# A change to a kernel

A Trainium2 kernel in Tile. Each change is traced through the code before it is run; then its result is given, and at the end why.

## The inputs

The reference program's inputs, by name, type and shape:

~~~text
L0_attn_x: float32 [4, 512, 256]
L0_attn_norm1_w: float32 [256]
L0_attn_wq: float32 [256, 128]
L0_attn_wk: float32 [256, 128]
L0_attn_wv: float32 [256, 256]
L0_attn_w_ig: float32 [256, 8]
L0_attn_b_ig: float32 [8]
L0_attn_w_fg: float32 [256, 8]
L0_attn_b_fg: float32 [8]
L0_attn_w_og: float32 [256, 256]
L0_attn_mh_w: float32 [256]
L0_attn_w_out: float32 [256, 256]
L0_attn_norm2_w: float32 [256]
L0_attn_w_gate: float32 [256, 1024]
L0_attn_w_up: float32 [256, 1024]
L0_attn_w_down: float32 [1024, 256]
L0_ffn_Wg: float32 [704, 256]
L0_ffn_Wu: float32 [704, 256]
L0_ffn_Wd: float32 [256, 704]
L0_ffn_Wr: float32 [8, 256]
L0_ffn_Ag: float32 [8, 16, 256]
L0_ffn_Bg: float32 [8, 704, 16]
L0_ffn_Au: float32 [8, 16, 256]
L0_ffn_Bu: float32 [8, 704, 16]
L0_ffn_Ad: float32 [8, 16, 704]
L0_ffn_Bd: float32 [8, 256, 16]
L1_attn_weight_qkv: float32 [768, 256]
L1_attn_weight_out: float32 [256, 256]
L1_ffn_w_gate: float32 [256, 1024]
L1_ffn_w_up: float32 [256, 1024]
L1_ffn_w_down: float32 [1024, 256]
~~~

## The kernel

This version passes the check below. Parts that the changes do not touch are left out, as marked.

~~~python
from contextlib import ExitStack
import concourse.bass as bass
import concourse.tile as tile
from concourse import mybir
from concourse.masks import make_identity
from concourse._compat import with_exitstack
F32 = mybir.dt.float32
AF = mybir.ActivationFunctionType
ALU = mybir.AluOpType
AX = mybir.AxisListType
P = 128
B, S, D = 4, 512, 256
NJ = S // P
KD = D // P
H, DQK, DV = 8, 16, 32
FF, NF = 1024, 1024 // P
DFF = 704
FCH = [(c * P, min(P, DFF - c * P)) for c in range((DFF + P - 1) // P)]
NFC = len(FCH)
E, R, K_TOP = 8, 16, 2
CAP = 15.0
LORA_SCALE = 2.0
AH, ADH = 16, 16
LOWEST = -3.0e38
FAR = 3.0e4
@with_exitstack
def layers_kernel(ctx: ExitStack, tc: tile.TileContext, io: dict, out: bass.AP):
    nc = tc.nc
    x_d = io["x"]
    const = ctx.enter_context(tc.tile_pool(name="const", bufs=1))
    wts = ctx.enter_context(tc.tile_pool(name="wts", bufs=1))
    xres = ctx.enter_context(tc.tile_pool(name="xres", bufs=1))
    dram = ctx.enter_context(tc.tile_pool(name="dram", bufs=2, space=bass.MemoryType.DRAM))
    psum = ctx.enter_context(tc.tile_pool(name="psum", bufs=1, space=bass.MemoryType.PSUM))
    count = [0]
    def new(pool, shape, tag, bufs=None, dtype=F32):
        count[0] += 1
        kw = {} if bufs is None else {"bufs": bufs}
        return pool.tile(shape, dtype, tag=tag, name=f"{tag}_{count[0]}", **kw)
    def mm_ps(name):
        count[0] += 1
        return psum.tile([P, 512], F32, tag="mm", bufs=7, name=f"{name}_{count[0]}")
    def acc_ps():
        return new(psum, [P, 512], "acc", 1)
    class InOrder:
        def __init__(self, engine):
            self.engine = engine
        def __getattr__(self, name):
            f = getattr(self.engine, name)
            def run(*args, **kw):
                return tc.keep_in_program_order(f(*args, **kw))
            return run
    pe, dve, act, pool = (InOrder(e) for e in (nc.tensor, nc.vector, nc.scalar, nc.gpsimd))
    class Flow:
        def __init__(self):
            self.now, self.streams = 0.0, []
        def add(self, gen, wait=0.0):
            self.streams.append([self.now + wait, gen])
        def step(self, s):
            wait = next(s[1], None)
            if wait is None:
                self.streams.remove(s)
            else:
                s[0] = self.now + wait
        def catch_up(self):
            while True:
                due = [s for s in self.streams if s[0] <= self.now]
                if not due:
                    return
                self.step(min(due, key=lambda s: s[0]))
        def until(self, done):
            while not done():
                s = min(self.streams, key=lambda s: s[0])
                self.now = max(self.now, s[0])
                self.step(s)
    flow = Flow()
    def mm(out, lhsT, rhs, start, stop, at_once=1):
        n = 1
        for m in out.shape[1:]:
            n *= m
        flow.now += 2 * max(0.107, n * 0.00084) / at_once
        pe.matmul(out, lhsT, rhs, start=start, stop=stop)
    def transpose(out, in_, eye):
        flow.now += 0.11
        pe.transpose(out, in_, eye)
    def load(t, src):
        nc.sync.dma_start(out=t, in_=src)
        return t
    def weight(name, n, tag=None, width=None):
        d = io[name]
        kk = d.shape[0] // P
        t = new(wts, [P, width or kk * n], tag or name)[:, 0 : kk * n].rearrange(
            "p (k n) -> p k n", n=n)
        return load(t, d.rearrange("(k p) n -> p k n", p=P))
    def column(name):
        t = new(const, [P, KD], name)
        return load(t, io[name].rearrange("(k p) -> p k", p=P))
    x_sb = []
    def load_x(j):
        t = new(xres, [P, B, D], f"x{j}")
        x_sb.append(load(t, x_d[:, j * P : (j + 1) * P, :].rearrange("b p d -> p b d")))
    load_x(0)
    norm1_c = column("norm1_w")
# ... lines 104 to 117 left out
    wguT = new(wts, [P, 2, KD, DFF], "wguT")
    for n, name in enumerate(("WgT", "WuT")):
        load(wguT[:, n, :, :], io[name].rearrange("(k p) n -> p k n", p=P))
    lora = new(wts, [P, 2 * DFF + NFC * E * R], "lora")
# ... lines 122 to 135 left out
    w_down = weight("w_down", D)
    for j in range(2, NJ):
        load_x(j)
    ident = new(const, [P, P], "ident")
    make_identity(nc, ident)
    ones = new(const, [B * H, P], "ones")
    nc.gpsimd.memset(ones, 1.0)
    mhalf = new(const, [P, B * H], "mhalf")
    nc.gpsimd.memset(mhalf, -0.5)
    parity = new(const, [P, 2], "parity")
    nc.vector.tensor_reduce(
        parity, ident.rearrange("p (a b c) -> p b a c", a=4, b=2, c=16), AX.XY, ALU.add
    )
    nc.vector.tensor_scalar_mul(parity, parity, DQK**-0.5)
    before = new(const, [P, E, E], "before")
    nc.gpsimd.memset(before, 1.0)
    nc.gpsimd.affine_select(
        out=before, in_=before, pattern=[[1, E], [-1, E]], compare_op=ALU.is_gt,
        fill=0.0, base=0, channel_multiplier=0,
    )
    late = new(const, [P, P], "late")
    nc.gpsimd.memset(late, 0.0)
    nc.gpsimd.affine_select(
        out=late, in_=late, pattern=[[1, P]], compare_op=ALU.is_ge, fill=FAR, base=0,
        channel_multiplier=-1)
    own_head = new(const, [P, H, DV + 1], "own_head")
    nc.gpsimd.memset(own_head, 1.0)
    for base, step in ((0, -DQK), (DQK - 1, DQK)):
        nc.gpsimd.affine_select(
            out=own_head, in_=own_head, pattern=[[step, H], [0, DV + 1]], compare_op=ALU.is_ge,
            fill=0.0, base=base, channel_multiplier=1 if step < 0 else -1)
    def inv_sqrt(o, i):
        n = i.shape[1]
        pool.tensor_tensor(out=o, in0=i, in1=mhalf[:, 0:n], op=ALU.pow)
    def layernorm(pool, x, xn):
        stats = new(pool, [P, NJ, 6], "stats", 2)
        mv = new(pool, [P, NJ, 2], "mv", 2)
        rstd = new(pool, [P, NJ], "rstd", 2)
        for j in range(NJ):
            dve.bn_stats(stats[:, j, :], x[:, j, :])
            dve.bn_aggr(mv[:, j, :], stats[:, j, :])
        dve.tensor_scalar(rstd, mv[:, :, 1], 1e-5, None, ALU.add)
        inv_sqrt(rstd, rstd)
        for j in range(NJ):
            dve.tensor_scalar(
                xn[:, j, :], x[:, j, :], mv[:, j, 0:1], rstd[:, j : j + 1], ALU.subtract, ALU.mult
            )
        return mv, rstd
    def transposed(src, dst, k, scale=None):
        pt = mm_ps("pt")
        for i in range(B):
            transpose(pt[:, i * P : (i + 1) * P], src(i, k), ident)
        if scale is None:
            act.copy(dst[:, k, :], pt)
        else:
            act.mul(dst[:, k, :], pt, scale[:, k : k + 1])
    def project(ps, w, xT, lo, n):
        for k in range(KD):
            mm(ps[0:n, :], w[:, k, lo : lo + n], xT[:, k, :], start=(k == 0), stop=(k == KD - 1))
    with ExitStack() as l0:
        wk0 = l0.enter_context(tc.tile_pool(name="l0", bufs=1))
        sm = l0.enter_context(tc.tile_pool(name="l0s", bufs=1))
        HB = H * B
        W = H * (DV + 1)
        def tmp():
            return new(wk0, [P, 512], "tmp", 7)
        def cols_of(i):
            return slice(i * P, (i + 1) * P)
        def by_head(t):
            return t.rearrange("p (h d) -> p h d", h=H)
        carry = {}
        state = [new(wk0, [P, H, DV + 1], f"state{b}") for b in range(B)]
        xns, rrs, xnTs, h2Ts, routes = {}, {}, {}, {}, {}
        attended, routed, mixed, added, passed = set(), set(), set(), set(), {-1}
        def front(j):
            xn = new(wk0, [P, B, D], "xn", 2)
            mv, rstd = layernorm(sm, x_sb[j], xn)
            rr = new(sm, [P, B], "rr", 2)
            dve.tensor_tensor(rr, rstd, rstd, ALU.mult)
            dve.tensor_tensor(rr, rr, mv[:, :, 1], ALU.mult)
            dve.tensor_scalar(rr, rr, 1e-6, None, ALU.add)
            inv_sqrt(rr, rr)
            yield 6
            xnT = new(wk0, [P, KD, S], "xnT", 2)
            for k in range(KD):
                transposed(lambda i, k: xn[:, i, k * P : (k + 1) * P], xnT, k)
                yield 0
            xns[j], rrs[j], xnTs[j] = xn, rr, xnT
            yield 3
            lg = mm_ps("lg")
            for b in range(B):
                for k in range(KD):
                    mm(lg[:, b * E : (b + 1) * E], xnT[:, k, cols_of(b)], wrT[:, k, :],
                       start=(k == 0), stop=(k == KD - 1))
            yield 1
            pr = new(sm, [P, B, E], "pr")
            dve.tensor_copy(pr, lg[:, 0 : B * E].rearrange("p (b e) -> p b e", e=E))
            st = new(sm, [P, B], "pst")
            dve.tensor_reduce(st, pr, AX.X, ALU.max)
            dve.tensor_tensor(pr, pr, st.unsqueeze(2).to_broadcast([P, B, E]), ALU.subtract)
            act.activation(pr, pr, AF.Exp)
            yield 3
            dve.tensor_reduce(st, pr, AX.X, ALU.add)
            dve.reciprocal(st, st)
            dve.tensor_tensor(pr, pr, st.unsqueeze(2).to_broadcast([P, B, E]), ALU.mult)
            own = pr.unsqueeze(3).to_broadcast([P, B, E, E])
            other = pr.unsqueeze(2).to_broadcast([P, B, E, E])
            gt, eq = (tmp()[:, 0 : B * E * E].rearrange("p (b e f) -> p b e f", e=E, f=E)
                      for _ in range(2))
            dve.tensor_tensor(gt, other, own, ALU.is_gt)
            dve.tensor_tensor(eq, other, own, ALU.is_equal)
            dve.tensor_tensor(
                eq, eq, before.unsqueeze(1).to_broadcast([P, B, E, E]), ALU.mult)
            dve.tensor_tensor(gt, gt, eq, ALU.add)
            rank = new(sm, [P, B, E], "rank")
            dve.tensor_reduce(rank, gt, AX.X, ALU.add)
            routes[j] = pr, rank
            routed.add(j)
        def mlstm(j):
            xn, rr, xb = xns[j], rrs[j], x_sb[j]
            first, last = j == 0, j == NJ - 1
            hin = new(wk0, [P, B, D], "normed")
            for i in range(B):
                act.mul(hin[:, i, :], xn[:, i, :], rr[:, i : i + 1])
            yield 2.5
            hinT = new(wk0, [P, KD, S], "featT", 2)
            for k in range(KD):
                transposed(lambda i, k: hin[:, i, k * P : (k + 1) * P], hinT, k, norm1_c)
                yield 0
            yield 2.5
            va = new(wk0, [P, B, H, DV + 1], "va")
            pool.memset(va[:, :, :, DV : DV + 1], 1.0)
            gz = new(sm, [P, B, 2 * H], "gz")
            for b in range(B):
                vp = mm_ps("vp")
                for k in range(KD):
                    mm(vp[:, 0 : D + 2 * H], hinT[:, k, cols_of(b)], wvg[:, k, :],
                       start=(k == 0), stop=(k == KD - 1))
                dve.tensor_tensor(gz[:, b, :], vp[:, D : D + 2 * H], gate_b, ALU.add)
                act.copy(va[:, b, :, 0:DV], by_head(vp[:, 0:D]))
                yield 0
            act.activation(gz, gz, AF.Tanh, scale=1.0 / CAP)
            fa = new(sm, [P, B, H], "fa")
            act.activation(fa, gz[:, :, H : 2 * H], AF.Abs, scale=CAP)
            fu = new(sm, [P, B, H], "fu")
            act.activation(fu, fa, AF.Exp, scale=-1.0)
            q_ps = mm_ps("q_ps")
            project(q_ps, wq, hinT, 0, P)
            qm = new(wk0, [P, 2, S], "qm")
            for s in range(2):
                dve.tensor_scalar_mul(qm[:, s, :], q_ps, parity[:, s : s + 1])
            while j - 1 not in passed:
                yield 0.5
            if not first:
                qs = new(wk0, [P, S], "qs")
                act.mul(qs, q_ps, DQK**-0.5)
            yield 0
            k_ps = mm_ps("k_ps")
            project(k_ps, wk, hinT, 0, P)
            kT = new(wk0, [P, S], "kT")
            act.copy(kT, k_ps)
            yield 1
            lg = new(sm, [P, 2, H, B], "lg")
            lf = lg[:, 0, :, :].rearrange("p h b -> p b h")
            dve.tensor_scalar_mul(
                lg[:, 1, :, :].rearrange("p h b -> p b h"), gz[:, :, 0:H], CAP)
            fz = new(sm, [P, B, H], "fz")
            dve.tensor_scalar(fz, fu, 2.0, None, ALU.add)
            dve.reciprocal(fz, fz)
            dve.tensor_tensor(fz, fz, fu, ALU.mult)
            fz2 = new(sm, [P, B, H], "fz2")
            dve.tensor_tensor(fz2, fz, fz, ALU.mult)
            fp = new(sm, [P, B, H], "fp")
            dve.tensor_scalar_mul(fp, fz2, 1.0 / 17.0)
            for n in range(15, 1, -2):
# ... lines 311 to 314 left out
            yield 0.8
            hr = new(wk0, [P, B, H, DV + 1], "hr")
            if not first:
                for b in range(B):
                    h_ps = mm_ps("h_ps")
                    mm(h_ps[:, 0:W], qs[:, cols_of(b)], state[b].rearrange("p h d -> p (h d)"),
                       start=True, stop=True)
                    act.copy(hr[:, b, :, :], by_head(h_ps[:, 0:W]))
            yield 1.5
            r_ps = mm_ps("r_ps")
            for n in range(2):
                transpose(
                    r_ps[0:HB, n * P : (n + 1) * P], lg[:, n, :, :].rearrange("p h b -> p (h b)"),
                    ident)
            f_row = new(sm, [HB, P], "f_row", 2)
            dve.tensor_tensor_scan(
                f_row, ones[:, 0:1].to_broadcast([HB, P]), r_ps[0:HB, 0:P],
                0.0 if first else carry["F"], ALU.mult, ALU.add)
            g_row = new(sm, [HB, P], "g_row")
            dve.tensor_tensor(g_row, r_ps[0:HB, P : 2 * P], f_row, ALU.subtract)
            m_row = new(sm, [HB, P], "m_row", 2)
            dve.tensor_tensor_scan(
                m_row, g_row, g_row, LOWEST if first else carry["M"], ALU.max, ALU.max)
            fm_row = new(sm, [HB, P], "fm_row")
            dve.tensor_tensor(fm_row, f_row, m_row, ALU.add)
            carry["F"], carry["M"] = f_row[:, P - 1 : P], m_row[:, P - 1 : P]
            if not last:
                m_end = new(sm, [HB, HB], "m_end")
                dve.tensor_scalar_mul(m_end, ident[0:HB, 0:HB], carry["M"])
            m_dram = new(dram, [HB, P], "m_dram")
            nc.sync.dma_start(out=m_dram, in_=m_row)
            by_parity = m_dram.rearrange("(r s b) t -> s r (b t)", s=2, b=B)
            ct = []
            for s in range(2):
                t = new(wk0, [P, H // 2, S], "ct", 2)
                nc.sync.dma_start(out=t, in_=by_parity[s].partition_broadcast(P))
                ct.append(t)
            yield 3
            t_ps = mm_ps("t_ps")
# ... lines 354 to 375 left out
                dve.tensor_tensor(dec[:, sub_n, :, :], carry["all"], m_all, ALU.subtract)
# ... lines 377 to 379 left out
            def spread_dec(n, b):
                return dec[:, n, :, b : b + 1].to_broadcast([P, H, DV + 1])
# ... lines 382 to 503 left out
                yp = mm_ps("yp")
# ... lines 505 to 531 left out
            h2Ts[j] = h2T
        def add_down(xb, bp, terms):
            yp = mm_ps("yp")
            for i in range(2):
                for n, (a, lo, w) in enumerate(terms):
                    mm(yp[:, i * D : (i + 1) * D], a[:, lo + i * P : lo + (i + 1) * P], w,
                       start=(n == 0), stop=(n == len(terms) - 1))
                    if n % 4 == 3:
                        yield 0
            xv = xb[:, bp : bp + 2, :].rearrange("p b d -> p (b d)")
            dve.tensor_tensor(xv, yp, xv, ALU.add)
        def mlp(j):
            h2T, xb = h2Ts[j], x_sb[j]
            aT = []
            for f in range(NF):
                gp, up = mm_ps("gp"), mm_ps("up")
                project(gp, w_gate, h2T, f * P, P)
                sl = tmp()
                act.activation(sl, gp, AF.Silu)
                yield
                project(up, w_up, h2T, f * P, P)
                aT.append(new(wk0, [P, S], "hid", 10))
                dve.tensor_tensor(aT[f], up, sl, ALU.mult)
                yield
            def down():
                for bp in range(0, B, 2):
                    yield from add_down(
                        xb, bp, [(aT[f], bp * P, w_down[:, f, :]) for f in range(NF)])
                added.add(j)
            flow.add(down(), 2.0)
        def experts(j):
            T = S // 2
            xnT, xb = xnTs[j], x_sb[j]
            pr, rank = routes[j]
            def spread(src):
                t = tmp().rearrange("p (b e r) -> p b e r", e=E, r=R)
                pool.tensor_copy(t, src.unsqueeze(3).to_broadcast([P, B, E, R]))
                yield
                ps = mm_ps("spread")
                for b in range(B):
                    transpose(
                        ps[:, cols_of(b)], t[:, b, :, :].rearrange("p e r -> p (e r)"), ident)
                return ps
            def base_of(half, c):
                f0, n = FCH[c]
                ps = mm_ps("base_ps")
                for m in range(2):
                    for k in range(KD):
                        mm(ps[0:n, m * T : (m + 1) * T], wguT[:, m, k, f0 : f0 + n],
                           xnT[:, k, half * T : (half + 1) * T], start=(k == 0),
                           stop=(k == KD - 1))
                base = new(wk0, [P, 2, T], "base", 2)
                act.copy(base[0:n, :, :], ps[0:n, :].rearrange("p (m t) -> p m t", m=2))
                return base
            low = []
            for n, w in enumerate((agT, auT)):
                lp = mm_ps("lp")
                project(lp, w, xnT, 0, P)
                t = tmp()
                act.mul(t, lp, LORA_SCALE)
                low.append(t)
                yield
            rank_ps = yield from spread(rank)
            rankT = new(wk0, [P, S], "rankT")
            act.copy(rankT, rank_ps)
            bases = [base_of(0, 0)]
            yield
            w_ps = yield from spread(pr)
            wT = new(wk0, [P, S], "wT")
            act.mul(wT, w_ps, LORA_SCALE)
            for n in range(2):
                own = new(wk0, [P, K_TOP, S], f"low{n}")
                for s in range(K_TOP):
                    dve.scalar_tensor_tensor(
                        own[:, s, :], rankT, float(s), low[n], ALU.is_equal, ALU.mult)
                low[n] = own
            def slots(t):
                return t.rearrange("p (s n) -> p s n", s=K_TOP)
            order = [(half, c) for half in range(2) for c in range(NFC)]
            ended = set()
            def project_down(dps, c, he):
                n = FCH[c][1]
                mm(dps, adT[0:n, c, :], he[0:n, :], start=(c == 0), stop=(c == NFC - 1))
            def finish(half, dps, pending, hb):
                here = slice(half * T, (half + 1) * T)
# ... lines 617 to 625 left out
                dve.tensor_tensor(t, dps, t, ALU.mult)
                dw = new(wk0, [P, T], "dw", 1)
                dve.tensor_tensor(dw, slots(t)[:, 0, :], slots(t)[:, 1, :], ALU.add)
                ended.add(half)
                yield 2
                terms = [(hb[c // 2][0:n, c % 2, :], 0, wdT[0:n, c, :])
                         for c, (_, n) in enumerate(FCH)]
                yield from add_down(xb, 2 * half, [*terms, (dw, 0, bdT)])
                if half == 1:
                    mixed.add(j)
            for i, (half, c) in enumerate(order):
                here = slice(half * T, (half + 1) * T)
                f0, n = FCH[c]
                if c == 0:
                    hb, pending = [], []
                base = bases.pop(0)
                if i + 1 < len(order):
                    bases.append(base_of(*order[i + 1]))
                    yield
                both = []
                for m, w in enumerate((bgT, buT)):
                    ps = mm_ps("delta")
                    mm(slots(ps)[0:n, :, :], w[:, f0 : f0 + n], low[m][:, :, here],
                       start=True, stop=True)
                    t = tmp()
                    dve.tensor_tensor(
                        slots(t)[0:n, :, :], slots(ps)[0:n, :, :],
                        base[0:n, m : m + 1, :].to_broadcast([n, K_TOP, T]), ALU.add)
                    both.append(t)
                    if m == 0:
                        act.activation(t[0:n, :], t[0:n, :], AF.Silu)
                    yield
                sl = new(wk0, [P, T], "sl", 2)
                act.activation(sl[0:n, :], base[0:n, 0, :], AF.Silu)
                if c % 2 == 0:
                    hb.append(new(wk0, [P, 2, T], "hid", 10))
                pool.tensor_tensor(
                    out=hb[c // 2][0:n, c % 2, :], in0=sl[0:n, :], in1=base[0:n, 1, :], op=ALU.mult)
                g, u = both
                pool.tensor_tensor(out=u[0:n, :], in0=u[0:n, :], in1=g[0:n, :], op=ALU.mult)
                pending.append((c, u))
                if len(pending) > 2:
                    if c == 2:
                        flow.until(lambda: half == 0 or 0 in ended)
                        dps = acc_ps()
                    project_down(dps, *pending.pop(0))
                    yield
                if c == NFC - 1:
                    flow.add(finish(half, dps, pending, hb))
                    yield
        def main():
            for j in range(NJ):
                flow.until(lambda: j in routed and (j == 0 or j - 1 in mixed))
                if j + 1 < NJ:
                    flow.add(following(j + 1))
                yield from experts(j)
                if j > 0:
                    flow.until(lambda: j - 1 in attended)
                    yield from mlp(j - 1)
            flow.until(lambda: NJ - 1 in attended)
            yield from mlp(NJ - 1)
        def following(j):
            yield 30
            while j >= 2 and j - 2 not in attended:
                yield 0.5
            yield from front(j)
        def attention_of_all():
            for j in range(NJ):
                while j not in xnTs or (j >= 2 and j - 2 not in added):
                    yield 0.5
                yield from mlstm(j)
                attended.add(j)
        flow.add(front(0))
        flow.add(attention_of_all())
        for _ in main():
            flow.catch_up()
        flow.until(lambda: not flow.streams)
    pe, dve, act, pool = nc.tensor, nc.vector, nc.scalar, nc.gpsimd
    qkvT = weight("qkvT", 3 * D, "WdT")
    f_gate = weight("f_gate", FF, "wguT", 4 * DFF)
    f_up = weight("f_up", FF, "lora", 2 * DFF + NFC * E * R)
    f_down = weight("f_down", D, "w_gate")
    aoT = weight("aoT", D, "w_out")
    with ExitStack() as l1:
        wk1 = l1.enter_context(tc.tile_pool(name="l1", bufs=2))
        sm = l1.enter_context(tc.tile_pool(name="l1s", bufs=2))
        def tmp1(tag, bufs):
            return new(wk1, [P, 512], tag, bufs)
        def attention(xT):
            q = new(wk1, [P, B, D], "q", 1)
            k = new(wk1, [P, B, D], "k", 1)
            v = new(wk1, [P, B, D], "v", 1)
            for l in range(B):
                qk_ps, v_ps = mm_ps("qk_ps"), mm_ps("v_ps")
                for ps, lo, n in ((qk_ps, 0, 2 * D), (v_ps, 2 * D, D)):
                    for kk in range(KD):
                        mm(ps[:, 0:n], xT[:, kk, l * P : (l + 1) * P], qkvT[:, kk, lo : lo + n],
                           start=(kk == 0), stop=(kk == KD - 1))
                nc.scalar.mul(q[:, l, :], qk_ps[:, 0:D], ADH**-0.5)
                nc.scalar.copy(k[:, l, :], qk_ps[:, D : 2 * D])
                nc.vector.tensor_copy(v[:, l, :], v_ps[:, 0:D])
            sc = new(sm, [P, B, B, AH], "sc")
            nc.gpsimd.memset(sc, LOWEST)
            for l in range(B):
                pd = new(wk1, [P, B, D], "pd")
                m = l + 1
                nc.gpsimd.tensor_tensor(
                    out=pd[:, 0:m, :], in0=k[:, 0:m, :],
                    in1=q[:, l : l + 1, :].to_broadcast([P, m, D]), op=ALU.mult)
                nc.vector.tensor_reduce(
                    sc[:, l, 0:m, :], pd[:, 0:m, :].rearrange("p m (h d) -> p m h d", d=ADH),
                    AX.X, ALU.add)
            st = new(sm, [P, B, AH], "st")
            by_m = sc.rearrange("p l m h -> p l h m")
            nc.vector.tensor_reduce(st, by_m, AX.X, ALU.max)
            stb = st.unsqueeze(2).to_broadcast([P, B, B, AH])
            nc.vector.tensor_tensor(sc, sc, stb, ALU.subtract)
            nc.scalar.activation(sc, sc, AF.Exp)
            nc.vector.tensor_reduce(st, by_m, AX.X, ALU.add)
            nc.vector.reciprocal(st, st)
            nc.vector.tensor_tensor(sc, sc, stb, ALU.mult)
            o = new(wk1, [P, B, D], "o", 1)
            for l in range(B):
                m = l + 1
                pd = new(wk1, [P, B, D], "pd")
                nc.gpsimd.tensor_tensor(
                    out=pd[:, 0:m, :].rearrange("p m (h d) -> p (m h) d", d=ADH),
                    in0=v[:, 0:m, :].rearrange("p m (h d) -> p (m h) d", d=ADH),
                    in1=sc[:, l, 0:m, :].rearrange("p m h -> p (m h)").unsqueeze(2).to_broadcast(
                        [P, m * AH, ADH]),
                    op=ALU.mult)
                nc.vector.tensor_reduce(
                    o[:, l, :], pd[:, 0:m, :].rearrange("p m c -> p c m"), AX.X, ALU.add)
            return o
        def sparsified(hs, aT, f0):
            a = []
            for t in hs:
                m = tmp1("abs", 5)
                nc.scalar.activation(m, t, AF.Abs)
                a.append(m)
            def flag(i, j, op=ALU.is_ge):
                t = tmp1("flag", 8)
                nc.vector.tensor_tensor(t, a[i], a[j], op)
                return t
            def total(x, y):
                t = tmp1("sum", 4)
                nc.gpsimd.tensor_tensor(out=t, in0=x, in1=y, op=ALU.add)
                return t
            c01, c02, d30 = flag(0, 1), flag(0, 2), flag(3, 0, ALU.is_gt)
            c12, c13, c23 = flag(1, 2), flag(1, 3), flag(2, 3)
            t0, t1, t2, t3 = total(c01, c02), total(c12, c13), total(c02, c12), total(c13, c23)
            nc.vector.scalar_tensor_tensor(t0, t0, -1.0, d30, ALU.add, ALU.is_ge)
            nc.vector.scalar_tensor_tensor(t1, t1, -1.0, c01, ALU.add, ALU.is_ge)
            nc.vector.tensor_tensor(t2, t2, c23, ALU.is_le)
            nc.vector.tensor_tensor(t3, t3, d30, ALU.is_le)
            for n, (keep, t) in enumerate(zip((t0, t1, t2, t3), hs)):
                nc.gpsimd.tensor_tensor(out=aT[:, f0 + n, :], in0=keep, in1=t, op=ALU.mult)
        for j in range(NJ):
            xt = x_sb[j]
            xn = new(wk1, [P, B, D], "xn", 1)
            layernorm(sm, xt, xn)
            xT = new(wk1, [P, KD, S], "xT")
            for k in range(KD):
                transposed(lambda l, k: xn[:, l, k * P : (k + 1) * P], xT, k)
            o = attention(xT)
            aT = new(wk1, [P, NF, S], "aT", 1)
            for f0 in range(0, NF, 4):
                hs = []
                for f in range(f0, f0 + 4):
                    gp, up = mm_ps("gp"), mm_ps("up")
                    project(gp, f_gate, xT, f * P, P)
                    project(up, f_up, xT, f * P, P)
                    t = tmp1("h", 6)
                    nc.scalar.activation(t, gp, AF.Silu)
                    nc.vector.tensor_tensor(t, up, t, ALU.mult)
                    hs.append(t)
                sparsified(hs, aT, f0)
            oT = new(wk1, [P, KD, S], "oT", 1)
            for k in range(KD):
                transposed(lambda l, k: o[:, l, k * P : (k + 1) * P], oT, k)
            terms = [(oT[:, k, :], aoT[:, k, :]) for k in range(KD)]
            terms += [(aT[:, f, :], f_down[:, f, :]) for f in range(NF)]
            for lp in range(0, B, 2):
                yp = mm_ps("yp")
                for l in (lp, lp + 1):
                    for n, (a, w) in enumerate(terms):
                        mm(yp[:, (l - lp) * D : (l - lp + 1) * D], a[:, l * P : (l + 1) * P], w,
                           start=(n == 0), stop=(n == len(terms) - 1))
                xv = xt[:, lp : lp + 2, :].rearrange("p l d -> p (l d)")
                nc.vector.tensor_tensor(xv, yp, xv, ALU.add)
            nc.sync.dma_start(
                out=out[:, j * P : (j + 1) * P, :].rearrange("l p d -> p l d"), in_=xt)
def kernel(**inputs):
    import numpy as np
    import concourse.bacc as bacc
    from concourse.bass_utils import run_bass_kernel_spmd
    a = {k: np.asarray(v) for k, v in inputs.items()}
    att, ffn = "L0_attn_", "L0_ffn_"
    laid = {"x": a[att + "x"]}
    for n in ("norm1_w", "wq", "wk", "wv", "w_ig", "b_ig", "w_fg", "b_fg", "w_og", "mh_w",
              "w_out", "norm2_w", "w_gate", "w_up", "w_down"):
        laid[n] = a[att + n]
    for n in ("Wg", "Wu", "Wd", "Wr"):
        laid[n + "T"] = a[ffn + n].T
    for n in ("Ag", "Au", "Ad"):
        laid[n + "T"] = a[ffn + n].reshape(E * R, -1).T
    for n in ("Bg", "Bu", "Bd"):
        laid[n + "T"] = a[ffn + n].transpose(0, 2, 1).reshape(E * R, -1)
    laid["qkvT"] = a["L1_attn_weight_qkv"].T
    laid["aoT"] = a["L1_attn_weight_out"].T
    for n in ("gate", "up"):
        w = a["L1_ffn_w_" + n].reshape(D, FF // 512, P, 4)
        laid["f_" + n] = w.transpose(0, 1, 3, 2).reshape(D, FF)
    w = a["L1_ffn_w_down"].reshape(FF // 512, P, 4, D)
    laid["f_down"] = w.transpose(0, 2, 1, 3).reshape(FF, D)
    nc = bacc.Bacc("TRN2", target_bir_lowering=False, num_devices=1)
    arrays, io = {}, {}
    for n, v in laid.items():
        v = np.ascontiguousarray(v)
        arrays[f"in_{n}"] = v
        io[n] = nc.dram_tensor(f"in_{n}", v.shape, mybir.dt.from_np(v.dtype), kind="ExternalInput").ap()
    out = nc.dram_tensor("out_0", (B, S, D), F32, kind="ExternalOutput").ap()
    with tile.TileContext(nc) as tc:
        layers_kernel(tc, io, out)
    r = run_bass_kernel_spmd(nc, [arrays], core_ids=[0])
    return r.results[0]["out_0"]
~~~

## The check

Each version is built for the chip and then run in the instruction-level simulator with its race detector on. The run must end, and the outputs must be finite and agree with the reference within bounds. A version can fail by a data race, a semaphore race, a deadlock, NaN or inf, wrong values, a read of memory that it has not written, or a refusal by the build. The simulator fills memory that was never written with NaN and refuses most reads of bytes that still belong to an earlier tile. Tile gives a tile its slot at its first write; tiles of one tag take their slots in the order in which the code first writes them, while other ready work may be reordered; a deadlock over slots is found when the kernel is built.

## Change 1, to the kernel above

~~~diff
--- before.py
+++ after.py
@@ -192,6 +192,18 @@
     def project(ps, w, xT, lo, n):
         for k in range(KD):
             mm(ps[0:n, :], w[:, k, lo : lo + n], xT[:, k, :], start=(k == 0), stop=(k == KD - 1))
+    both = ctx.enter_context(tc.tile_pool(name="both", bufs=2))
+    xTs = {}
+    def front_rows(j):
+        xn = new(both, [P, B, D], "xn")
+        layernorm(both, x_sb[j], xn)
+        yield 6
+        xT = new(both, [P, KD, S], "xnT")
+        for k in range(KD):
+            transposed(lambda l, k: xn[:, l, k * P : (k + 1) * P], xT, k)
+            yield 0
+        yield 2
+        xTs[j] = xT
     with ExitStack() as l0:
         wk0 = l0.enter_context(tc.tile_pool(name="l0", bufs=1))
         sm = l0.enter_context(tc.tile_pool(name="l0s", bufs=1))
@@ -208,15 +220,15 @@
         xns, rrs, xnTs, h2Ts, routes = {}, {}, {}, {}, {}
         attended, routed, mixed, added, passed = set(), set(), set(), set(), {-1}
         def front(j):
-            xn = new(wk0, [P, B, D], "xn", 2)
-            mv, rstd = layernorm(sm, x_sb[j], xn)
+            xn = new(both, [P, B, D], "xn")
+            mv, rstd = layernorm(both, x_sb[j], xn)
             rr = new(sm, [P, B], "rr", 2)
             dve.tensor_tensor(rr, rstd, rstd, ALU.mult)
             dve.tensor_tensor(rr, rr, mv[:, :, 1], ALU.mult)
             dve.tensor_scalar(rr, rr, 1e-6, None, ALU.add)
             inv_sqrt(rr, rr)
             yield 6
-            xnT = new(wk0, [P, KD, S], "xnT", 2)
+            xnT = new(both, [P, KD, S], "xnT")
             for k in range(KD):
                 transposed(lambda i, k: xn[:, i, k * P : (k + 1) * P], xnT, k)
                 yield 0
@@ -683,6 +695,7 @@
                     flow.until(lambda: j - 1 in attended)
                     yield from mlp(j - 1)
             flow.until(lambda: NJ - 1 in attended)
+            flow.add(front_rows(0))
             yield from mlp(NJ - 1)
         def following(j):
             yield 30
@@ -700,121 +713,154 @@
         for _ in main():
             flow.catch_up()
         flow.until(lambda: not flow.streams)
-    pe, dve, act, pool = nc.tensor, nc.vector, nc.scalar, nc.gpsimd
     qkvT = weight("qkvT", 3 * D, "WdT")
     f_gate = weight("f_gate", FF, "wguT", 4 * DFF)
     f_up = weight("f_up", FF, "lora", 2 * DFF + NFC * E * R)
     f_down = weight("f_down", D, "w_gate")
     aoT = weight("aoT", D, "w_out")
     with ExitStack() as l1:
-        wk1 = l1.enter_context(tc.tile_pool(name="l1", bufs=2))
-        sm = l1.enter_context(tc.tile_pool(name="l1s", bufs=2))
-        def tmp1(tag, bufs):
-            return new(wk1, [P, 512], tag, bufs)
-        def attention(xT):
-            q = new(wk1, [P, B, D], "q", 1)
-            k = new(wk1, [P, B, D], "k", 1)
-            v = new(wk1, [P, B, D], "v", 1)
+        wk1 = l1.enter_context(tc.tile_pool(name="l1", bufs=1))
+        sm = l1.enter_context(tc.tile_pool(name="l1s", bufs=1))
+        outs, halves = {}, {}
+        def attend_rows(j, q, k, v):
+            sc = new(sm, [P, B, B, AH], "sc", 2)
+            pool.memset(sc, LOWEST)
+            for l in range(B):
+                m = l + 1
+                pd = new(wk1, [P, B, D], "pd", 2)
+                pool.tensor_tensor(
+                    out=pd[:, 0:m, :], in0=k[:, 0:m, :],
+                    in1=q[:, l : l + 1, :].to_broadcast([P, m, D]), op=ALU.mult)
+                yield 0.7 * m
+                dve.tensor_reduce(
+                    sc[:, l, 0:m, :], pd[:, 0:m, :].rearrange("p m (h d) -> p m h d", d=ADH),
+                    AX.X, ALU.add)
+                yield 0.3
+            yield 1
+            st = new(sm, [P, B, AH], "st", 2)
+            by_m = sc.rearrange("p l m h -> p l h m")
+            dve.tensor_reduce(st, by_m, AX.X, ALU.max)
+            stb = st.unsqueeze(2).to_broadcast([P, B, B, AH])
+            dve.tensor_tensor(sc, sc, stb, ALU.subtract)
+            act.activation(sc, sc, AF.Exp)
+            yield 4
+            dve.tensor_reduce(st, by_m, AX.X, ALU.add)
+            dve.reciprocal(st, st)
+            dve.tensor_tensor(sc, sc, stb, ALU.mult)
+            yield 2
+            o = new(wk1, [P, B, D], "o", 1)
+            for l in range(B):
+                m = l + 1
+                pd = new(wk1, [P, B, D], "pd", 2)
+                pool.tensor_tensor(
+                    out=pd[:, 0:m, :].rearrange("p m (h d) -> p (m h) d", d=ADH),
+                    in0=v[:, 0:m, :].rearrange("p m (h d) -> p (m h) d", d=ADH),
+                    in1=sc[:, l, 0:m, :].rearrange("p m h -> p (m h)").unsqueeze(2).to_broadcast(
+                        [P, m * AH, ADH]),
+                    op=ALU.mult)
+                yield 0.7 * m
+                dve.tensor_reduce(
+                    o[:, l, :], pd[:, 0:m, :].rearrange("p m c -> p c m"), AX.X, ALU.add)
+                yield 0.3
+            outs[j] = o
+        def sparsified(j, hs, hm, aT):
+            BF = mybir.dt.bfloat16
+            def flags(n, tag):
+                return new(wk1, [P, n, S], tag, 2, BF)
+            yield 1.5
+            c0123 = flags(2, "c0123")
+            dve.tensor_tensor(c0123, hm[:, 0:4:2, :], hm[:, 1:4:2, :], ALU.is_ge)
+            yield 0.5
+            c0213 = flags(2, "c0213")
+            dve.tensor_tensor(c0213, hm[:, 0:2, :], hm[:, 2:4, :], ALU.is_ge)
+            yield 0.5
+            rest = flags(2, "rest")
+            c12, d30 = rest[:, 0, :], rest[:, 1, :]
+            dve.tensor_tensor(c12, hm[:, 1, :], hm[:, 2, :], ALU.is_ge)
+            dve.tensor_tensor(d30, hm[:, 3, :], hm[:, 0, :], ALU.is_gt)
+            yield 0.5
+            t03, t21 = flags(2, "t03"), flags(2, "t21")
+            dve.tensor_tensor(t03, c0123, c0213, ALU.add)
+            dve.tensor_tensor(
+                t21, c0213, rest[:, 0:1, :].to_broadcast([P, 2, S]), ALU.add)
+            yield 0.5
+            keep = new(wk1, [P, 4, S], "keep", 2, BF)
+            for n, (t, other, op) in enumerate((
+                    (t03[:, 0, :], d30, ALU.is_gt), (t21[:, 1, :], c0123[:, 0, :], ALU.is_gt),
+                    (t21[:, 0, :], c0123[:, 1, :], ALU.is_le), (t03[:, 1, :], d30, ALU.is_le))):
+                dve.tensor_tensor(keep[:, n, :], t, other, op)
+            yield 0.5
+            for n in range(0, 4, 2):
+                dve.tensor_tensor(
+                    aT[:, n : n + 2, :], keep[:, n : n + 2, :], hs[:, n : n + 2, :], ALU.mult)
+                yield 0.5
+            halves.setdefault(j, []).append(aT)
+        def finish_rows(j):
+            xt = x_sb[j]
+            while j not in outs:
+                yield 0.5
+            yield 1
+            o = outs[j]
+            oT = new(wk1, [P, KD, S], "oT", 1)
+            for k in range(KD):
+                transposed(lambda l, k: o[:, l, k * P : (k + 1) * P], oT, k)
+                yield 0
+            while len(halves.get(j, ())) < 2:
+                yield 0.5
+            yield 1
+            terms = [(oT[:, k, :], aoT[:, k, :]) for k in range(KD)]
+            terms += [(a[:, n, :], f_down[:, 4 * i + n, :])
+                      for i, a in enumerate(halves[j]) for n in range(4)]
+            for lp in range(0, B, 2):
+                yp = mm_ps("yp")
+                for l in (lp, lp + 1):
+                    for n, (a, w) in enumerate(terms):
+                        mm(yp[:, (l - lp) * D : (l - lp + 1) * D], a[:, l * P : (l + 1) * P], w,
+                           start=(n == 0), stop=(n == len(terms) - 1))
+                        if n % 5 == 4:
+                            yield 0.8
+                xv = xt[:, lp : lp + 2, :].rearrange("p l d -> p (l d)")
+                dve.tensor_tensor(xv, yp, xv, ALU.add)
+            nc.sync.dma_start(
+                out=out[:, j * P : (j + 1) * P, :].rearrange("l p d -> p l d"), in_=xt)
+        def rows(j):
+            xT = xTs[j]
+            q, k, v = (new(wk1, [P, B, D], n, 1) for n in "qkv")
             for l in range(B):
                 qk_ps, v_ps = mm_ps("qk_ps"), mm_ps("v_ps")
                 for ps, lo, n in ((qk_ps, 0, 2 * D), (v_ps, 2 * D, D)):
                     for kk in range(KD):
                         mm(ps[:, 0:n], xT[:, kk, l * P : (l + 1) * P], qkvT[:, kk, lo : lo + n],
                            start=(kk == 0), stop=(kk == KD - 1))
-                nc.scalar.mul(q[:, l, :], qk_ps[:, 0:D], ADH**-0.5)
-                nc.scalar.copy(k[:, l, :], qk_ps[:, D : 2 * D])
-                nc.vector.tensor_copy(v[:, l, :], v_ps[:, 0:D])
-            sc = new(sm, [P, B, B, AH], "sc")
-            nc.gpsimd.memset(sc, LOWEST)
-            for l in range(B):
-                pd = new(wk1, [P, B, D], "pd")
-                m = l + 1
-                nc.gpsimd.tensor_tensor(
-                    out=pd[:, 0:m, :], in0=k[:, 0:m, :],
-                    in1=q[:, l : l + 1, :].to_broadcast([P, m, D]), op=ALU.mult)
-                nc.vector.tensor_reduce(
-                    sc[:, l, 0:m, :], pd[:, 0:m, :].rearrange("p m (h d) -> p m h d", d=ADH),
-                    AX.X, ALU.add)
-            st = new(sm, [P, B, AH], "st")
-            by_m = sc.rearrange("p l m h -> p l h m")
-            nc.vector.tensor_reduce(st, by_m, AX.X, ALU.max)
-            stb = st.unsqueeze(2).to_broadcast([P, B, B, AH])
-            nc.vector.tensor_tensor(sc, sc, stb, ALU.subtract)
-            nc.scalar.activation(sc, sc, AF.Exp)
-            nc.vector.tensor_reduce(st, by_m, AX.X, ALU.add)
-            nc.vector.reciprocal(st, st)
-            nc.vector.tensor_tensor(sc, sc, stb, ALU.mult)
-            o = new(wk1, [P, B, D], "o", 1)
-            for l in range(B):
-                m = l + 1
-                pd = new(wk1, [P, B, D], "pd")
-                nc.gpsimd.tensor_tensor(
-                    out=pd[:, 0:m, :].rearrange("p m (h d) -> p (m h) d", d=ADH),
-                    in0=v[:, 0:m, :].rearrange("p m (h d) -> p (m h) d", d=ADH),
-                    in1=sc[:, l, 0:m, :].rearrange("p m h -> p (m h)").unsqueeze(2).to_broadcast(
-                        [P, m * AH, ADH]),
-                    op=ALU.mult)
-                nc.vector.tensor_reduce(
-                    o[:, l, :], pd[:, 0:m, :].rearrange("p m c -> p c m"), AX.X, ALU.add)
-            return o
-        def sparsified(hs, aT, f0):
-            a = []
-            for t in hs:
-                m = tmp1("abs", 5)
-                nc.scalar.activation(m, t, AF.Abs)
-                a.append(m)
-            def flag(i, j, op=ALU.is_ge):
-                t = tmp1("flag", 8)
-                nc.vector.tensor_tensor(t, a[i], a[j], op)
-                return t
-            def total(x, y):
-                t = tmp1("sum", 4)
-                nc.gpsimd.tensor_tensor(out=t, in0=x, in1=y, op=ALU.add)
-                return t
-            c01, c02, d30 = flag(0, 1), flag(0, 2), flag(3, 0, ALU.is_gt)
-            c12, c13, c23 = flag(1, 2), flag(1, 3), flag(2, 3)
-            t0, t1, t2, t3 = total(c01, c02), total(c12, c13), total(c02, c12), total(c13, c23)
-            nc.vector.scalar_tensor_tensor(t0, t0, -1.0, d30, ALU.add, ALU.is_ge)
-            nc.vector.scalar_tensor_tensor(t1, t1, -1.0, c01, ALU.add, ALU.is_ge)
-            nc.vector.tensor_tensor(t2, t2, c23, ALU.is_le)
-            nc.vector.tensor_tensor(t3, t3, d30, ALU.is_le)
-            for n, (keep, t) in enumerate(zip((t0, t1, t2, t3), hs)):
-                nc.gpsimd.tensor_tensor(out=aT[:, f0 + n, :], in0=keep, in1=t, op=ALU.mult)
-        for j in range(NJ):
-            xt = x_sb[j]
-            xn = new(wk1, [P, B, D], "xn", 1)
-            layernorm(sm, xt, xn)
-            xT = new(wk1, [P, KD, S], "xT")
-            for k in range(KD):
-                transposed(lambda l, k: xn[:, l, k * P : (k + 1) * P], xT, k)
-            o = attention(xT)
-            aT = new(wk1, [P, NF, S], "aT", 1)
+                    yield
+                act.mul(q[:, l, :], qk_ps[:, 0:D], ADH**-0.5)
+                act.copy(k[:, l, :], qk_ps[:, D : 2 * D])
+                act.copy(v[:, l, :], v_ps[:, 0:D])
+            flow.add(attend_rows(j, q, k, v), 1)
+            if j + 1 < NJ:
+                flow.add(front_rows(j + 1), 10)
             for f0 in range(0, NF, 4):
-                hs = []
-                for f in range(f0, f0 + 4):
+                hs = new(wk1, [P, 4, S], "hs", 2)
+                hm = new(wk1, [P, 4, S], "hm", 1)
+                aT = new(wk1, [P, 4, S], "aT", 3)
+                for n in range(4):
                     gp, up = mm_ps("gp"), mm_ps("up")
-                    project(gp, f_gate, xT, f * P, P)
-                    project(up, f_up, xT, f * P, P)
-                    t = tmp1("h", 6)
-                    nc.scalar.activation(t, gp, AF.Silu)
-                    nc.vector.tensor_tensor(t, up, t, ALU.mult)
-                    hs.append(t)
-                sparsified(hs, aT, f0)
-            oT = new(wk1, [P, KD, S], "oT", 1)
-            for k in range(KD):
-                transposed(lambda l, k: o[:, l, k * P : (k + 1) * P], oT, k)
-            terms = [(oT[:, k, :], aoT[:, k, :]) for k in range(KD)]
-            terms += [(aT[:, f, :], f_down[:, f, :]) for f in range(NF)]
-            for lp in range(0, B, 2):
-                yp = mm_ps("yp")
-                for l in (lp, lp + 1):
-                    for n, (a, w) in enumerate(terms):
-                        mm(yp[:, (l - lp) * D : (l - lp + 1) * D], a[:, l * P : (l + 1) * P], w,
-                           start=(n == 0), stop=(n == len(terms) - 1))
-                xv = xt[:, lp : lp + 2, :].rearrange("p l d -> p (l d)")
-                nc.vector.tensor_tensor(xv, yp, xv, ALU.add)
-            nc.sync.dma_start(
-                out=out[:, j * P : (j + 1) * P, :].rearrange("l p d -> p l d"), in_=xt)
+                    project(gp, f_gate, xT, (f0 + n) * P, P)
+                    act.activation(hs[:, n, :], gp, AF.Silu)
+                    yield
+                    project(up, f_up, xT, (f0 + n) * P, P)
+                    dve.tensor_tensor(hs[:, n, :], up, hs[:, n, :], ALU.mult)
+                    act.activation(hm[:, n, :], hs[:, n, :], AF.Abs)
+                    yield
+                flow.add(sparsified(j, hs, hm, aT))
+            flow.add(finish_rows(j))
+        def all_rows():
+            for j in range(NJ):
+                flow.until(lambda: j in xTs)
+                yield from rows(j)
+        for _ in all_rows():
+            flow.catch_up()
+        flow.until(lambda: not flow.streams)
 def kernel(**inputs):
     import numpy as np
     import concourse.bacc as bacc
~~~

### Trace

1. The diff, in order.
 - Hunk 1: pool `both` (bufs 2), `front_rows` with tags `xn`, `xnT`, `stats`, `mv`, `rstd`, and dict `xTs`.
 - Hunk 2: `front(j)` takes `xn`, `xnT` and the norm statistics from `both`.
 - Hunk 3: `front_rows(0)` joins the flow before `mlp(NJ - 1)`.
 - Hunk 4: the rebinding to plain engines goes, so layer 1 keeps the `InOrder` wrappers. Layer 1 becomes streams: `attend_rows` (`sc` 2, `pd` 2, `st` 2, `o` 1), `sparsified` (bf16 flags, `keep`), `finish_rows` (`oT` 1, `yp`), `rows` (`q`, `k`, `v` 1; `hs` 2, `hm` 1, `aT` 3).

2. Names. Does `both = []` in `experts` break the pool? It is local to `experts`; `front` reads the outer `both`. `layernorm(pool, ...)` shadows `pool` only inside itself, and `inv_sqrt` uses the outer engine. Closed.

3. Does `front_rows(0)` read `x_sb[0]` too early? It is added once 3 is in `attended`. Attention of 2 needed 0 in `added`, and `experts(1)` needed 0 in `mixed`, so both add-backs into x0 are already written in code. Closed.

4. Operands. The flags are bf16 in SBUF and hold 0, 1 or 2, which are exact. In `t21`, entry 0 is c02+c12 and entry 1 is c13+c12. keep0 is c01+c02 > d30, which equals the old c01+c02-1 >= d30 for integers; keep1 is likewise the old test. GpSimd touches SBUF only. `keep * hs` mixes bf16 with fp32; VectorE computes in fp32 by the Trainium skill's VectorE page. Closed.

5. PSUM. `gp` and `up` get slots at their first matmuls, and each is read soon after. `qk_ps`/`v_ps` are written before a yield and read after it. The seven `mm` slots suffice only while ScalarE keeps draining them.

6. Single buffers. `v` has one slot. The writer is `act.copy(v[:, l, :], v_ps[:, 0:D])` in `rows(j+1)`; the last reader is the `pool.tensor_tensor` with `in0=v[:, 0:m, :]` at l=3 in `attend_rows(j)`. Is that reader placed in code before the next writer? Nothing explicit waits: `all_rows` tests only `j in xTs`. The flow clock decides the order and can be run by hand.

7. Clock. A 512-column `mm` adds 0.860, a 256-column one 0.430, a transpose 0.11. One qkv row costs 2.580; each FFN yield follows 1.720. Set t=0 after the qkv of `rows(0)`; `attend_rows(0)` is due at 1, `front_rows(1)` at 10. `catch_up` runs only at main yields.
 - 1.72: `pd` l=0. 3.44: reduce. 5.16: l=1. 6.88: reduce. 8.60: l=2, due 10.70.
 - 10.32: `front_rows(1)` starts. 12.04: reduce l=2. 13.76: `pd` l=3, due 16.56.
 - 17.20: transposes add 0.88, reaching 18.08. The l=3 reduce and the step to `yield 1` fall here; due 19.08.
 - 19.80: max, subtract, Exp; due 23.80. 23.24 is too early, so 24.96: normalise; due 26.96.
 - 26.68 is too early, so 28.40: second loop, l=0; due 29.10.
 This is the sixteenth and last FFN yield of `rows(0)`. Only l=0 of the four reads of `v(0)` is emitted. xTs[1] was set at 21.52, so `rows(1)` starts at once.

8. `rows(1)`.
 - 30.98: qkv l=0 matmuls; attend(0) emits reduce l=0. The main stream then emits ScalarE copies q(1), k(1), v(1) for l=0. v(0) readers l=1, 2, 3 come later in code.
 - 33.57: attend(0) `pd` l=1, due 34.97. 36.15: its reduce, due 36.45. 38.73: `pd` l=2, due 40.83.
 - ScalarE copies l=3; attend(1) due 39.73; the `gp` matmuls bring 40.45 and `act.activation(hs[:, 0, :], gp, AF.Silu)` is emitted. attend(0) is not due (40.83). attend(1) is, and emits its memset and its `pd` l=0.
 - 42.17: `up` matmuls, then `dve.tensor_tensor(hs[:, 0, :], up, hs[:, 0, :], ALU.mult)`. Only after the following yield does attend(0) emit reduce l=2, and later `pd` l=3.

9. Could the late emission be harmless, the copy simply waiting for `v(0)`? Free reordering could allow it. But `InOrder.run` passes every instruction through `tc.keep_in_program_order`, and the removed rebinding means this now covers layer 1. Following the waits:
 - ScalarE: the v(1) l=0 copy is the first write of v(1), so it needs the one `v` slot. v(0) must be released, which needs its l=3 reader on GpSimd.
 - GpSimd: that reader writes a new `pd`. The order of `pd` tiles is l=1, l=2, attend(1) l=0, then l=3 of attend(0). With two slots, l=3 needs the slot of l=2, hence `dve.tensor_reduce` for l=2.
 - VectorE: that reduce stands behind the `hs` multiply of `rows(1)`.
 - The multiply needs the Silu result, and the Silu stands on ScalarE behind the v(1) copy.
 The circle closes: v(1) copy, v(0) l=3 read, `pd` l=2 reduce, `hs` multiply, Silu, v(1) copy.

10. Is there a second path, or an escape? attend(1) `pd` l=0 reads only q and k of l=0, copied before the v copy, and its slot is freed by reduce l=1, which precedes the multiply. It neither blocks nor helps. PE is caught too: v_ps of l=0 stays held, and with qk_ps of l=0 freed, the tiles of l=1, l=2 and qk_ps of l=3 fill the pool, so v_ps of l=3 cannot start and `gp` never begins. `sparsified` and `finish_rows(0)` add no matmul before `outs[0]`, so the clock above is not shifted.

11. Remaining places. `oT` and `hm` have one slot each; `hm` of the next half is written by ScalarE while `sparsified` comparisons of the earlier half may be later in code on VectorE, behind a multiply. At 13.76 the first half ends; its `hm` reads run to about 23, while the second half's `hm` is first written near 17. That copy waits for comparisons standing behind later `hs` multiplies. The n=0 multiply needs only its own Silu, but the n=1 one (emitted near 21) needs a Silu behind the stalled Abs, and the last comparison, with `c12`/`d30`, is emitted at 21.52, after it. This is a second circle, met in `rows(0)` already.

12. Check of that order: sparsified steps are 15.48 (start), 17.64 (`c0123`), 19.80 (`c0213`), 21.52 (`rest`). Main at 17.20 emits the n=0 multiply and Abs before its yield; n=1 Silu precedes 19.80; the n=1 multiply precedes the 21.52 catch-up. `hm` has one slot, so it holds.

13. Weighed: arithmetic, names and x0's readiness close. Two slot circles follow from the emission order under the in-order engines, `hm` first and `v` next, independent of data. The forecast is a deadlock, expected while the kernel is built.

Verdict before the run: it deadlocks (chance of passing: 4 in 100).

### Result

The version deadlocked.

~~~text
DeadlockException: Deadlock detected!
Tile hm_1011_3813 (needed by I-3823, InstActivation from kernel.py::51) is waiting for a slot of tag 'hm' of pool 'l1' (bufs=1); all of that tag's slots are held by hm_991_3743.
Tile up_1030_3880 (needed by I-3885, InstMatmult from kernel.py::51) is waiting for a slot of tag 'mm' of pool 'psum' (bufs=7); all of that tag's slots are held by gp_1019_3840, gp_1024_3858, gp_1029_3879, pt_1016_3825, pt_1018_3834, up_1020_3841, up_1025_3859.
If the tiles on a line above must be live at the same time, raise bufs= for their tag or give some of them another tag.
  line 894, in kernel: with tile.TileContext(nc) as tc:
~~~

## Trying a fix

Step 11 found this: `hm_1011_3813`, needed by ScalarE's I-3823, waits for the single slot of `hm_991_3743`. The seven full `mm` slots stopping I-3885 follow from the stalled ScalarE. Step 9's `v` circle is a second fault. Both need the old reads emitted before the new write.

~~~diff
--- before.py
+++ after.py
@@ -722,5 +722,5 @@
         wk1 = l1.enter_context(tc.tile_pool(name="l1", bufs=1))
         sm = l1.enter_context(tc.tile_pool(name="l1s", bufs=1))
-        outs, halves = {}, {}
+        outs, halves, compared = {}, {}, []
         def attend_rows(j, q, k, v):
             sc = new(sm, [P, B, B, AH], "sc", 2)
@@ -779,4 +779,5 @@
             dve.tensor_tensor(c12, hm[:, 1, :], hm[:, 2, :], ALU.is_ge)
             dve.tensor_tensor(d30, hm[:, 3, :], hm[:, 0, :], ALU.is_gt)
+            compared.append(j)
             yield 0.5
             t03, t21 = flags(2, "t03"), flags(2, "t21")
@@ -834,4 +835,5 @@
                            start=(kk == 0), stop=(kk == KD - 1))
                     yield
+                flow.until(lambda: j == 0 or j - 1 in outs)
                 act.mul(q[:, l, :], qk_ps[:, 0:D], ADH**-0.5)
                 act.copy(k[:, l, :], qk_ps[:, D : 2 * D])
@@ -851,4 +853,5 @@
                     project(up, f_up, xT, (f0 + n) * P, P)
                     dve.tensor_tensor(hs[:, n, :], up, hs[:, n, :], ALU.mult)
+                    flow.until(lambda: len(compared) >= 2 * j + f0 // 4)
                     act.activation(hm[:, n, :], hs[:, n, :], AF.Abs)
                     yield
~~~

Every read of the old `hm`, `q`, `k` and `v` now precedes the next first write in code, without any added space. The awaited streams are already in the flow, so neither wait can run dry. The shifted clock is the risk for `oT`, `aT` and `hs`; by count `finish_rows` makes its last read near main yield 18 of the next row, and the next one starts after yield 20. At most five `mm` slots are held. A hidden SBUF or numerical fault remains possible. Chance of passing: 88 in 100.

The patched version passed the check.

The run confirms the patched version, but not which hunk was needed; it was not run on a chip. The wait on `compared` cures the `hm` circle. "is a second fault" is false for `rows(1)`, where step 9 puts it: the `yield` of the qkv loop stands inside `for ps, lo, n in`, so each `l` has two, and the l=3 read of `v(0)` is emitted before the first Silu of `rows(1)`. The wait on `outs` is thus more order than that place needs. "near main yield 18" and "after yield 20" are false as well: a row has 24 main yields, eight of them in the qkv loop, and by a hand count the last `oT` read of row 0 comes at about the fourteenth of `rows(1)`, so the order still holds there. "Both need the old reads emitted" is false: another slot, if it fits, also serves. `o` and `oT` still rely on the clock.

## Why change 1 failed

A first write of a one-slot tag waits for the old tile's last reader. With `InOrder` kept for layer 1 by the removed rebinding, that reader must not stand behind work that waits for an instruction which the writing engine holds behind that write. Before the change, plain engines were used, and `sparsified` emitted all comparisons of its `abs` tiles before the next group's code began, so the old readers always came first.

On a chip. The build stops while the instructions are being ordered, so no program exists and nothing reaches a chip.

The trace in hindsight. Steps 11 and 12 decided it: the `hm` circle, with its order of emission.

Step 11, "its `hm` reads run to about 23", is false: the last is emitted at 21.52, as step 12 has it.

Step 10, "v_ps of l=3 cannot start", is false even if the v(1) copy were stuck: one held v_ps, two tiles each for l=1 and l=2, and qk_ps of l=3 make six, so v_ps of l=3 would take the seventh slot and `gp` would be the first without one. Step 10's "It neither blocks nor helps" is false too: by step 9's own order, the attend(1) `pd` takes the slot that l=1 frees, and only for that reason would l=3 need the slot of l=2.

Step 8 is false: it gives each `l` of the qkv loop one yield, but there are two, at 30.12 and 30.98 for l=0. The reduce of l=0 falls at 30.12 and `pd` l=1 at 30.98, before the v(1) copy of l=0; `pd` l=2 falls at 33.57, its reduce at 36.15 and `pd` l=3 at 37.87.

So step 9, "The circle closes", and step 13, "Two slot circles", are false. `pd` l=3 comes before the `pd` of attend(1) and needs only the slot that the reduce of l=1 frees, and that reduce stands before the `hs` multiply. The v(1) copy waits for that read, and nothing ahead of the read waits for the copy. The message names `hm` and the `mm` slots, not `v` or `pd`.

To carry over. When layer code is split into streams under per-engine program order, check for each tag, whatever its number of slots, whether the last reader of the tile whose slot is reused is emitted before the new tile's first write, and if not, whether that reader or an instruction ahead of it on its engine waits, directly or through others, for something queued behind that write.
